# A change to a kernel

A Trainium2 kernel in Tile for eight cores. Each change is traced through the code before it is run; then its result is given, and at the end why.

## The inputs

From the reference program:

~~~python
kernel_name = 'mk_macaron_d2_jaxref_r4_8c5c6d'
~~~

The reference program's inputs, by name, type and shape, before any split over the cores:

~~~text
L0_attn_x: bfloat16 [8, 512, 256]
L0_attn_wq: bfloat16 [256, 256]
L0_attn_wk: bfloat16 [256, 256]
L0_attn_wv: bfloat16 [256, 256]
L0_attn_in_proj_w: bfloat16 [768, 256]
L0_attn_in_proj_b: bfloat16 [768]
L0_attn_out_w: bfloat16 [256, 256]
L0_attn_out_b: bfloat16 [256]
L0_ffn_Wg: bfloat16 [256, 8]
L0_ffn_W1: bfloat16 [8, 256, 1024]
L0_ffn_b1: bfloat16 [8, 1024]
L0_ffn_W2: bfloat16 [8, 1024, 256]
L0_ffn_b2: bfloat16 [8, 256]
L1_attn_w_q: bfloat16 [16, 256, 64]
L1_attn_w_k: bfloat16 [16, 256, 64]
L1_attn_w_v: bfloat16 [16, 256, 64]
L1_attn_w_o: bfloat16 [1024, 256]
L1_ffn_gate_w: bfloat16 [16, 256]
L1_ffn_w1: bfloat16 [16, 256, 128]
L1_ffn_w2: bfloat16 [16, 128, 256]
L1_ffn_w3: bfloat16 [16, 256, 128]
L1_ffn_ws1: bfloat16 [256, 256]
L1_ffn_ws2: bfloat16 [256, 256]
L1_ffn_ws3: bfloat16 [256, 256]
~~~

## The kernel

This version passes the check below.

~~~python
import numpy as np
from concourse import mybir
import concourse.bass as bass
F32 = mybir.dt.float32
F16 = mybir.dt.float16
BF = mybir.dt.bfloat16
ALU = mybir.AluOpType
ACTF = mybir.ActivationFunctionType
AX = mybir.AxisListType
PE = mybir.EngineType.PE
def input_shard_spec():
    return {"L0_attn_x": (("core_a", "core_b", "hbm"), None, None)}
def _tables():
    i = np.arange(128, dtype=np.float32)
    theta = (np.float32(10000.0) ** (np.float32(-2.0) * (i - np.float32(1.0)) / np.float32(256))).astype(np.float32)
    ang = (theta[:, None] * np.arange(512, dtype=np.float32)[None, :]).astype(np.float32)
    cos = np.cos(ang.astype(np.float64)).astype(np.float32)
    sin = np.sin(ang.astype(np.float64)).astype(np.float32)
    r, c = np.arange(64), np.arange(128)
    big = np.float32(-60000.0)
    pA, mA = np.zeros((128, 2, 128), np.float32), np.zeros((128, 2, 128), np.float32)
    for t in range(2):
        seg = c[None, :] - 64 * t == r[:, None]
        pA[0:64, t] = pA[64:128, t] = (seg & (r[:, None] > 0)) | ((c[None, :] >= 64 * (t + 1)) & (r[:, None] == 0))
        mA[0:64, t] = mA[64:128, t] = (seg & (r[:, None] < 63)) | ((c[None, :] < 64 * t) & (r[:, None] == 63))
    pB = np.where((r[:, None] == 0) | (r[:, None] > r[None, :]), big, 0.0).astype(np.float32)
    mB = np.where((r[:, None] == 63) | (r[None, :] > r[:, None]), big, 0.0).astype(np.float32)
    pB, mB = np.concatenate([pB, pB], 0), np.concatenate([mB, mB], 0)
    return cos, sin, np.eye(128, dtype=np.float32), pA.reshape(128, 256), pB, mA.reshape(128, 256), mB
class K:
    def __init__(self, tc, ins, outs):
        self.tc, self.nc, self.ins, self.out = tc, tc.nc, ins, outs[0]
    def load_first(self):
        nc, cp, ins = self.nc, self.cp, self.ins
        x_in = ins["L0_attn_x"]
        xbf = self.xp.tile([128, 4, 256], BF, name="xbf")
        for i in range(4):
            nc.sync.dma_start(out=xbf[:, i, :], in_=x_in[0, i * 128:(i + 1) * 128, :])
        nc.scalar.preload_act_table(ACTF.Gelu)
        cos, sin, eye, pA, pB, mA, mB = _tables()
        c = np.arange(128)
        self.t = {}
        for n, arr in (("eye", eye), ("cos", cos), ("sin", sin), ("pA", pA), ("pB", pB), ("mA", mA), ("mB", mB),
                       ("hm", (c[:, None] // 32 % 2 == np.arange(2)[None, :])), ("msel", (c[:, None, None] % 64 == 32 * np.arange(2)[None, :, None]) & (np.ones((1, 1, 128)) > 0)), ("blk", (c[:, None] // 16 == c[None, :] // 16)), ("sel8", (c[:, None] == 16 * np.arange(8)[None, :]))):
            self.t[n] = nc.inline_tensor(np.ascontiguousarray(arr.astype(np.float32)), name="t_" + n)
        self.idh = cp.tile([128, 128], F16, name="idh")
        self.idb = cp.tile([128, 128], BF, name="idb")
        self.id8 = cp.tile([8, 8], F32, name="id8")
        self.blk = cp.tile([128, 128], BF, name="blk")
        self.sel8 = cp.tile([128, 8], F32, name="sel8")
        nc.gpsimd.dma_start(out=self.idh[:], in_=self.t["eye"][:])
        nc.gpsimd.dma_start(out=self.idb[:], in_=self.t["eye"][:])
        self.wg = cp.tile([128, 2, 8], BF, name="wg")
        nc.scalar.dma_start(out=self.wg[:], in_=ins["L0_ffn_Wg"].rearrange("(k p) e -> p k e", p=128))
        b1n = self.xp.tile([64, 128], BF, name="b1n")
        nc.scalar.dma_start(out=b1n[:], in_=ins["L0_ffn_b1"].rearrange("e (m f) -> (e m) f", f=128))
        nc.scalar.dma_start(out=self.id8[:], in_=self.t["eye"][0:8, 0:8])
        nc.gpsimd.dma_start(out=self.blk[:], in_=self.t["blk"][:])
        nc.scalar.dma_start(out=self.sel8[:], in_=self.t["sel8"][:])
        self.mhalf = cp.tile([128, 4], F32, name="mhalf")
        nc.vector.memset(self.mhalf[:], -0.5)
        self.ones_b = cp.tile([128, 128], BF, name="ones_b")
        nc.vector.memset(self.ones_b[:], 1.0)
        self.ones_f = cp.tile([128, 128], F32, name="ones_f")
        nc.vector.memset(self.ones_f[:], 1.0)
        self.w1 = self.bw.tile([128, 8, 2, 1024], BF, name="w1", tag="w1")
        self.w2 = self.bw.tile([128, 8, 8, 256], BF, name="w2", tag="w2")
        self.b2 = cp.tile([8, 256], BF, name="b2")
        for e in range(8):
            nc.sync.dma_start(out=self.w1[:, e], in_=ins["L0_ffn_W1"][e].rearrange("(k p) f -> p k f", p=128))
        nc.sync.dma_start(out=self.b2[:], in_=ins["L0_ffn_b2"][:, :])
        self.x = cp.tile([128, 4, 256], F32, name="x")
        for i in range(4):
            nc.vector.tensor_copy(self.x[:, i, :], xbf[:, i, :])
        self.b1T = cp.tile([128, 64], F32, name="b1T")
        ps = self.pt.tile([128, 1024], BF, name="psb1", tag="T")
        nc.tensor.transpose(ps[:, 0:64], b1n[:], self.idb[0:64, 0:64])
        nc.vector.tensor_copy(self.b1T[:], ps[:, 0:64])
    def load_dma2(self):
        nc, cp, ins = self.nc, self.cp, self.ins
        self.cos = cp.tile([128, 512], F32, name="cos")
        self.sin = cp.tile([128, 512], F32, name="sin")
        self.pA = cp.tile([128, 2, 128], BF, name="pA")
        self.pB = cp.tile([128, 64], BF, name="pB")
        self.mA = cp.tile([128, 2, 128], BF, name="mA")
        self.mB = cp.tile([128, 64], BF, name="mB")
        nc.sync.dma_start(out=self.cos[:], in_=self.t["cos"][:])
        nc.sync.dma_start(out=self.sin[:], in_=self.t["sin"][:])
        nc.gpsimd.dma_start(out=self.pA[:], in_=self.t["pA"].rearrange("p (s c) -> p s c", s=2))
        nc.gpsimd.dma_start(out=self.pB[:], in_=self.t["pB"][:])
        nc.gpsimd.dma_start(out=self.mA[:], in_=self.t["mA"].rearrange("p (s c) -> p s c", s=2))
        nc.gpsimd.dma_start(out=self.mB[:], in_=self.t["mB"][:])
        self.va = cp.tile([128, 4, 16, 32], F16, name="va")
        nc.vector.memset(self.va[:], 0.0)
        self.hm = cp.tile([128, 2], F32, name="hm")
        nc.gpsimd.dma_start(out=self.hm[:], in_=self.t["hm"][:])
        self.msel = cp.tile([128, 2, 128], F16, name="msel")
        nc.gpsimd.dma_start(out=self.msel[:], in_=self.t["msel"][:])
        self.wn = wn = {}
        for n in ("wq", "wk", "wv"):
            wn[n] = self.sp.tile([128, 2, 256], BF, name="n" + n)
            nc.sync.dma_start(out=wn[n][:], in_=ins["L0_attn_" + n].rearrange("(p two) i -> p two i", two=2))
        self.ipn = self.sp.tile([128, 6, 256], BF, name="ipn")
        nc.sync.dma_start(out=self.ipn[:], in_=ins["L0_attn_in_proj_w"].rearrange("(m p) i -> p m i", p=128))
        self.own = self.sp.tile([128, 2, 256], BF, name="own")
        nc.sync.dma_start(out=self.own[:], in_=ins["L0_attn_out_w"].rearrange("(m p) i -> p m i", p=128))
        self.bb = self.sp.tile([128, 2, 4], BF, name="bb")
        nc.gpsimd.memset(self.bb[:], 0.0)
        for qi in range(2):
            src = ins["L0_attn_in_proj_b"][qi * 256:(qi + 1) * 256].rearrange("(g h d) -> h d g", g=4, h=4)
            for h in range(4):
                nc.sync.dma_start(out=self.bb[h * 32:h * 32 + 16, qi, :], in_=src[h])
        self.vb = cp.tile([1, 256], BF, name="vb")
        nc.sync.dma_start(out=self.vb[:], in_=ins["L0_attn_in_proj_b"][512:768].unsqueeze(0))
        self.ob = cp.tile([1, 256], BF, name="ob")
        nc.sync.dma_start(out=self.ob[:], in_=ins["L0_attn_out_b"][:].unsqueeze(0))
        for e in range(8):
            nc.sync.dma_start(out=self.w2[:, e], in_=ins["L0_ffn_W2"][e].rearrange("(m p) d -> p m d", p=128))
        self.gwn = self.sp.tile([16, 256], BF, name="gwn")
        nc.sync.dma_start(out=self.gwn[:], in_=ins["L1_ffn_gate_w"][:, :])
        c = np.arange(128)
        selL = np.zeros((128, 4, 64), np.float32)
        selB = np.zeros((128, 4, 128), np.float32)
        for s_ in range(4):
            selL[:, s_, s_::4] = 1.0
            selB[s_, s_, 0:64] = 1.0
            selB[64 + s_, s_, 64:128] = 1.0
        tl = nc.inline_tensor(selL.reshape(128, 256), name="t_selL")
        tb = nc.inline_tensor(selB.reshape(128, 512), name="t_selB")
        self.selL = cp.tile([128, 4, 64], BF, name="selL")
        self.selB = cp.tile([128, 4, 128], BF, name="selB")
        nc.gpsimd.dma_start(out=self.selL[:], in_=tl.rearrange("p (s c) -> p s c", s=4))
        nc.gpsimd.dma_start(out=self.selB[:], in_=tb.rearrange("p (s c) -> p s c", s=4))
    def load_ffn1(self):
        nc, ins = self.nc, self.ins
        F = self.bw.tile([128, 16384], BF, name="fw", tag="w1")
        self.f1 = F[:, 0:4096].rearrange("p (e k f) -> p e k f", k=2, f=128)
        self.f3 = F[:, 4096:8192].rearrange("p (e k f) -> p e k f", k=2, f=128)
        self.f2 = F[:, 8192:12288].rearrange("p (e d) -> p e d", d=256)
        self.s1, self.s3, self.s2 = (F[:, 12288 + 512 * i:12800 + 512 * i].rearrange("p (k f) -> p k f", k=2) for i in range(3))
        for t, n in ((self.s1, "ws1"), (self.s3, "ws3"), (self.s2, "ws2")):
            nc.sync.dma_start(out=t, in_=ins["L1_ffn_" + n].rearrange("(k p) f -> p k f", p=128))
        for e4 in range(4):
            sl = slice(4 * e4, 4 * e4 + 4)
            for t, n in ((self.f1, "w1"), (self.f3, "w3")):
                for dk in range(2):
                    nc.sync.dma_start(out=t[:, sl, dk, :], in_=ins["L1_ffn_" + n][sl, dk * 128:(dk + 1) * 128, :].rearrange("e p f -> p e f"))
            nc.sync.dma_start(out=self.f2[:, sl], in_=ins["L1_ffn_w2"][sl].rearrange("e p d -> p e d"))
    def load_attn1(self):
        nc, ins = self.nc, self.ins
        A = self.bw.tile([128, 16384], BF, name="aww", tag="w2")
        self.aw = {}
        for i, n in enumerate(("q", "k", "v")):
            t = A[:, 2048 * i:2048 * (i + 1)].rearrange("p (k h c) -> p k h c", k=2, c=64)
            for dk in range(2):
                nc.sync.dma_start(out=t[:, dk], in_=ins["L1_attn_w_" + n][:, dk * 128:(dk + 1) * 128, :].rearrange("h p c -> p h c"))
            self.aw[n] = t
        self.awo = A[:, 6144:8192].rearrange("p (k d) -> p k d", d=256)
        nc.sync.dma_start(out=self.awo, in_=ins["L1_attn_w_o"].rearrange("(k p) d -> p k d", p=128))
    def prep_attn0(self):
        nc, cp = self.nc, self.cp
        self.wT = {}
        owp = self.sp.tile([128, 2, 16, 32], BF, name="owp")
        nc.vector.memset(owp[:], 0.0)
        nc.gpsimd.tensor_copy(owp[:, :, :, 0:16], self.own.rearrange("p m (h d) -> p m h d", d=16)[:])
        for n in ("wq", "wk", "wv"):
            ps = self.pt.tile([128, 2, 2, 128], BF, name="psw", tag="T")
            for dk in range(2):
                for eo in range(2):
                    nc.tensor.transpose(ps[:, dk, eo, :], self.wn[n][:, eo, dk * 128:(dk + 1) * 128], self.idb[:])
            t = cp.tile([128, 2, 2, 128], BF, name="T" + n)
            nc.vector.tensor_copy(t[:], ps[:])
            self.wT[n] = t
            yield
        for qi, n in enumerate(("q", "k")):
            t = cp.tile([128, 2, 16, 32], BF, name="ip" + n)
            nc.vector.memset(t[:], 0.0)
            ps = self.pt.tile([128, 2, 2, 128], BF, name="psw", tag="T")
            for eo in range(2):
                for m in range(2):
                    nc.tensor.transpose(ps[:, eo, m, :], self.ipn[:, 2 * qi + m, eo::2], self.idb[:])
            nc.vector.tensor_scalar(out=t[:, :, :, 0:16], in0=ps.rearrange("p e m (h d) -> p e (m h) d", d=16)[:],
                                    scalar1=0.25 if n == "q" else 1.0, scalar2=None, op0=ALU.mult)
            self.wT["ip" + n] = t
            yield
        t = cp.tile([128, 2, 256], BF, name="ipv")
        ps = self.pt.tile([128, 2, 2, 128], BF, name="psw", tag="T")
        for eo in range(2):
            for m in range(2):
                nc.tensor.transpose(ps[:, eo, m, :], self.ipn[:, 4 + m, eo::2], self.idb[:])
        nc.vector.tensor_copy(t[:], ps.rearrange("p e m o -> p e (m o)")[:])
        self.wT["ipv"] = t
        yield
        t = cp.tile([128, 4, 256], BF, name="owT")
        ps = self.pt.tile([128, 4, 2, 128], BF, name="psw2", tag="T")
        for g in range(4):
            for m in range(2):
                nc.tensor.transpose(ps[:, g, m, :], owp.rearrange("p m h d -> p m (h d)")[:, m, g * 128:(g + 1) * 128], self.idb[:])
        nc.vector.tensor_copy(t[:], ps.rearrange("p g m o -> p g (m o)")[:])
        self.wT["ow"] = t
        yield
        self.bq = cp.tile([128, 4], F32, name="bq")
        self.bk = cp.tile([128, 4], F32, name="bk")
        nc.vector.tensor_scalar(out=self.bq[:], in0=self.bb[:, 0, :], scalar1=0.25, scalar2=None, op0=ALU.mult)
        nc.vector.tensor_copy(self.bk[:], self.bb[:, 1, :])
        self.gwT = cp.tile([128, 2, 16], BF, name="gwT")
        ps = self.pt.tile([128, 2, 16], BF, name="psg", tag="T")
        for dk in range(2):
            nc.tensor.transpose(ps[:, dk, :], self.gwn[:, dk * 128:(dk + 1) * 128], self.idb[0:16, 0:16])
        nc.vector.tensor_copy(self.gwT[:], ps[:])
    def ln_hl(self, lo=True, keep=False):
        nc, sp = self.nc, self.sp
        xn = sp.tile([128, 4, 256], F32, name="xn", tag="xn")
        xh = sp.tile([128, 4, 256], F16, name="xh", tag="xh")
        xhT = sp.tile([128, 2, 512], F16, name="xhT", tag="xhT")
        st = sp.tile([128, 4, 6], F32, name="st", tag="st")
        mv = sp.tile([128, 4, 2], F32, name="mv", tag="mv")
        ve = sp.tile([128, 4], F32, name="ve", tag="ve")
        rs = sp.tile([128, 4], F32, name="rs", tag="rs")
        nb = sp.tile([128, 4], F32, name="nb", tag="nb")
        if lo:
            xl = sp.tile([128, 4, 256], F16, name="xl", tag="xl")
            xlT = sp.tile([128, 2, 512], F16, name="xlT", tag="xlT")
        for i in range(4):
            h = slice(i, i + 1)
            nc.vector.bn_stats(out=st[:, i, :], in_=self.x[:, i, :])
            nc.vector.bn_aggr(out=mv[:, i, :], in_=st[:, i, :])
            nc.vector.tensor_scalar(out=ve[:, h], in0=mv[:, i, 1:2], scalar1=1e-5, scalar2=None, op0=ALU.add)
            nc.gpsimd.tensor_tensor(out=rs[:, h], in0=ve[:, h], in1=self.mhalf[:, h], op=ALU.pow)
        for i in range(4):
            h = slice(i, i + 1)
            nc.vector.tensor_scalar(out=xh[:, i, :], in0=self.x[:, i, :], scalar1=mv[:, i, 0:1], scalar2=rs[:, h],
                                    op0=ALU.subtract, op1=ALU.mult)
            ps = self.pt.tile([128, 2, 128], F16, name="psxh", tag="T")
            for dk in range(2):
                nc.tensor.transpose(ps[:, dk, :], xh[:, i, dk * 128:(dk + 1) * 128], self.idh[:])
            (nc.scalar.copy if i % 2 == 0 else nc.vector.tensor_copy)(xhT[:, :, i * 128:(i + 1) * 128], ps[:])
            if lo or keep:
                nc.vector.scalar_tensor_tensor(out=nb[:, h], in0=mv[:, i, 0:1], scalar=-1.0, in1=rs[:, h], op0=ALU.mult, op1=ALU.mult)
                nc.scalar.activation(xn[:, i, :], self.x[:, i, :], ACTF.Identity, scale=rs[:, h], bias=nb[:, h])
        if lo:
            for i in range(4):
                nc.vector.tensor_tensor(out=xl[:, i, :], in0=xn[:, i, :], in1=xh[:, i, :], op=ALU.subtract)
                ps = self.pt.tile([128, 2, 128], F16, name="psxl", tag="T")
                for dk in range(2):
                    nc.tensor.transpose(ps[:, dk, :], xl[:, i, dk * 128:(dk + 1) * 128], self.idh[:])
                nc.scalar.copy(xlT[:, :, i * 128:(i + 1) * 128], ps[:])
            return xhT, xlT
        return xn, xhT
    def topk(self, xhT, xlT, res):
        nc, sp, tc = self.nc, self.sp, self.tc
        pk = self.pk
        zl = pk.tile([8, 512], F32, name="zl", tag="K")
        n = 0
        for src in (xhT, xlT):
            for dk in range(2):
                nc.tensor.matmul(zl[:], lhsT=self.wg[:, dk, :], rhs=src[:, dk, :], start=n == 0, stop=n == 3)
                n += 1
        ST = sp.tile([8, 512], F32, name="ST", tag="ST")
        nc.scalar.activation(ST[:], zl[:], ACTF.Tanh, scale=0.5)
        nc.vector.tensor_scalar(out=ST[:], in0=ST[:], scalar1=0.5, scalar2=0.5, op0=ALU.mult, op1=ALU.add)
        Sm = sp.tile([128, 32], F32, name="Sm", tag="Sm")
        nc.scalar.dma_start(out=Sm[:], in_=ST.rearrange("e (c j) -> e c j", j=32)[:])
        ev = self.ev
        with tc.collective(replica_groups=[list(range(8))], shared_outs=[ev[:]], sems=1) as cc:
            (recv,) = cc.sems
            inc = cc.remote_dma_broadcast_einops(ev[:], Sm[:], remote_sem=recv, repeat="R p f -> S p R f")
            cc.wait_inc(recv, inc, acquire=[ev[:]])
        yield
        Sp = pk.tile([128, 4, 8], F32, name="Sp", tag="K")
        for i in range(4):
            nc.tensor.transpose(Sp[:, i, :], ST[:, i * 128:(i + 1) * 128], self.id8[:])
        S = sp.tile([128, 4, 8], F32, name="S", tag="S")
        nc.vector.tensor_copy(S[:], Sp[:])
        thr = sp.tile([128, 1], F32, name="thr", tag="thr")
        nc.vector.memset(thr[:], 0.5)
        evf = ev.rearrange("p r j -> p (r j)")
        yield
        NIT = 24
        for it in range(NIT):
            cmp = sp.tile([128, 256], BF, name="cmp", tag="cmp")
            cn = sp.tile([128, 1], BF, name="cn", tag="cn")
            with nc.allow_low_precision(reason="counts up to 256 are exact"):
                nc.vector.tensor_scalar(out=cmp[:], in0=evf[:], scalar1=thr[:, 0:1], scalar2=None, op0=ALU.is_ge, op1=ALU.add, accum_out=cn[:])
            tot = pk.tile([128, 1], F32, name="tot", tag="K")
            nc.tensor.matmul(tot[:], lhsT=self.blk[:], rhs=cn[:], start=True, stop=True)
            u = sp.tile([128, 1], F32, name="u", tag="u")
            last = it == NIT - 1
            s = 2.0 ** -(it + 2) if not last else 2.0 ** -(it + 1)
            nc.vector.tensor_scalar(out=u[:], in0=tot[:], scalar1=1023.5, scalar2=2.0 * s if not last else s, op0=ALU.is_ge, op1=ALU.mult)
            nc.vector.scalar_tensor_tensor(out=thr[:], in0=u[:], scalar=-s, in1=thr[:], op0=ALU.add, op1=ALU.add)
            yield
        t8 = sp.tile([128, 8], F32, name="t8", tag="t8")
        nc.vector.tensor_scalar(out=t8[:], in0=self.sel8[:], scalar1=thr[:, 0:1], scalar2=None, op0=ALU.mult)
        tb = pk.tile([128, 8], F32, name="tb", tag="K")
        nc.tensor.matmul(tb[:], lhsT=self.ones_f[:], rhs=t8[:], start=True, stop=True)
        tbs = sp.tile([128, 8], F32, name="tbs", tag="tbs")
        nc.vector.tensor_copy(tbs[:], tb[:])
        coef = sp.tile([128, 4, 8], F32, name="coef", tag="coef")
        nc.vector.tensor_tensor(out=coef[:], in0=S[:], in1=tbs.unsqueeze(1).to_broadcast([128, 4, 8]), op=ALU.is_ge)
        nc.vector.scalar_tensor_tensor(out=coef[:], in0=coef[:], scalar=0.5, in1=S[:], op0=ALU.mult, op1=ALU.mult)
        coefh = sp.tile([128, 4, 8], F16, name="coefh", tag="coefh")
        nc.vector.tensor_copy(coefh[:], coef[:])
        yield
        ctp = pk.tile([8, 4, 128], F16, name="ctp", tag="K")
        for i in range(4):
            nc.tensor.transpose(ctp[:, i, :], coefh[:, i, :], self.idh[:])
        cT = sp.tile([8, 4, 128], F16, name="cT", tag="cT")
        nc.vector.tensor_copy(cT[:], ctp[:])
        res["coef"], res["cT"] = coef, cT
        yield
    def ffn0(self, first):
        nc, sp, tc = self.nc, self.sp, self.tc
        with tc.psum_pool(name="pt", bufs=2, reuse_waits="tile") as self.pt, tc.psum_pool(name="pk", bufs=1, reuse_waits="tile") as self.pk, \
                tc.psum_pool(name="ph", bufs=3, reuse_waits="tile") as ph, tc.psum_pool(name="po", bufs=2, reuse_waits="tile") as po:
            if first:
                self.load_first()
            else:
                tc.keep_in_program_order(nc.scalar.preload_act_table(ACTF.Gelu))
            xhT, xlT = self.ln_hl()
            if first:
                self.load_dma2()
            res = {}
            tk = self.topk(xhT, xlT, res)
            hs = []
            blk = 0
            prep = self.prep_attn0() if first else None
            def w2tile(i):
                psb = self.pk.tile([128, 256], F32, name="psb", tag="K")
                nc.tensor.matmul(psb[:], lhsT=res["cT"][:, i, :], rhs=self.b2[:], start=True, stop=True)
                for e in range(8):
                    ps = (po.tile([128, 256], F32, name="pso", tag="O") if e % 2 else ph.tile([128, 256], F32, name="pso", tag="H"))
                    for m in range(8):
                        nc.tensor.matmul(ps[:], lhsT=hs[e][:, m, i * 128:(i + 1) * 128], rhs=self.w2[:, e, m, :], start=m == 0, stop=m == 7)
                    if e == 0:
                        nc.vector.tensor_tensor(out=self.x[:, i, :], in0=psb[:], in1=self.x[:, i, :], op=ALU.add)
                    nc.vector.scalar_tensor_tensor(out=self.x[:, i, :], in0=ps[:], scalar=res["coef"][:, i, e:e + 1], in1=self.x[:, i, :],
                                                   op0=ALU.mult, op1=ALU.add)
            with tc.manual_schedule(engines={PE}):
                for e in range(8):
                    h = self.hp.tile([128, 8, 512], BF, name="h%d" % e)
                    for m in range(8):
                        ps = ph.tile([128, 512], F32, name="psh", tag="H")
                        for dk in range(2):
                            nc.tensor.matmul(ps[:], lhsT=self.w1[:, e, dk, m * 128:(m + 1) * 128], rhs=xhT[:, dk, :], start=dk == 0, stop=dk == 1)
                        nc.scalar.activation(h[:, m, :], ps[:], ACTF.Gelu, bias=self.b1T[:, e * 8 + m:e * 8 + m + 1])
                        blk += 1
                        if blk in (2, 8) or (blk >= 15 and blk % 2):
                            next(tk, None)
                        if first and blk >= 40 and blk % 3 == 0:
                            next(prep, None)
                    hs.append(h)
                for _ in tk:
                    pass
                if first:
                    for _ in prep:
                        pass
                else:
                    self.load_ffn1()
                w2tile(0)
            for i in range(1, 4):
                w2tile(i)
    def attn0(self):
        nc, sp, ap, tc = self.nc, self.sp, self.ap, self.tc
        NLE = "natural_log_exp_and_others"
        with tc.psum_pool(name="pt", bufs=2, reuse_waits="tile") as self.pt, tc.psum_pool(name="pr", bufs=3, reuse_waits="tile") as pr:
            tc.keep_in_program_order(nc.scalar.preload_act_table_set(NLE))
            xhT, xlT = self.ln_hl()
            y = {}
            va = self.va
            with tc.manual_schedule(engines={PE, mybir.EngineType.Pool, mybir.EngineType.Activation}):
                for n in ("wq", "wk"):
                    ps = pr.tile([128, 2, 512], F32, name="psr", tag="R")
                    for eo in range(2):
                        c = 0
                        for src in (xhT, xlT):
                            for dk in range(2):
                                nc.tensor.matmul(ps[:, eo, :], lhsT=self.wT[n][:, dk, eo, :], rhs=src[:, dk, :], start=c == 0, stop=c == 3)
                                c += 1
                    t1 = ap.tile([128, 2, 512], F32, name="t1", tag="t1")
                    t2 = ap.tile([128, 2, 512], F32, name="t2", tag="t2")
                    yh = ap.tile([128, 2, 512], BF, name="yh" + n, tag="yh" + n)
                    yf = ap.tile([128, 2, 512], F32, name="yf", tag="yf" + n)
                    yl = ap.tile([128, 2, 512], BF, name="yl" + n, tag="yl" + n)
                    for eo in range(2):
                        nc.vector.tensor_tensor(out=t1[:, eo, :], in0=ps[:, eo, :], in1=self.cos[:], op=ALU.mult)
                        nc.vector.tensor_tensor(out=t2[:, eo, :], in0=ps[:, 1 - eo, :], in1=self.sin[:], op=ALU.mult)
                        op = ALU.add if eo == 0 else ALU.subtract
                        nc.vector.tensor_tensor(out=yf[:, eo, :], in0=t1[:, eo, :], in1=t2[:, eo, :], op=op)
                        nc.scalar.copy(yh[:, eo, :], yf[:, eo, :])
                        nc.gpsimd.tensor_tensor(out=yl[:, eo, :], in0=yf[:, eo, :], in1=yh[:, eo, :], op=ALU.subtract)
                    y[n] = (yh, yl)
                ps = pr.tile([128, 2, 512], F32, name="psr", tag="R")
                for eo in range(2):
                    for dk in range(2):
                        nc.tensor.matmul(ps[:, eo, :], lhsT=self.wT["wv"][:, dk, eo, :], rhs=xhT[:, dk, :], start=dk == 0, stop=dk == 1)
                vf = ap.tile([128, 2, 512], F32, name="vf", tag="vf")
                v1 = ap.tile([128, 2, 512], F32, name="v1", tag="v1")
                v2 = ap.tile([128, 2, 512], F32, name="v2", tag="v2")
                yv = ap.tile([128, 2, 512], F16, name="yv", tag="yv")
                nc.scalar.copy(vf[:], ps[:])
                for eo in range(2):
                    nc.gpsimd.tensor_tensor(out=v1[:, eo, :], in0=vf[:, eo, :], in1=self.cos[:], op=ALU.mult)
                    nc.gpsimd.tensor_tensor(out=v2[:, eo, :], in0=vf[:, 1 - eo, :], in1=self.sin[:], op=ALU.mult)
                    nc.gpsimd.tensor_tensor(out=yv[:, eo, :], in0=v1[:, eo, :], in1=v2[:, eo, :], op=ALU.add if eo == 0 else ALU.subtract)
            y["wv"] = (yv,)
        with tc.psum_pool(name="pa", bufs=3, reuse_waits="tile") as pa, tc.psum_pool(name="pb2", bufs=1, reuse_waits="tile") as pb:
            T4 = lambda n, dt=F16: ap.tile([128, 4, 512], dt, name=n)
            kh, kl = T4("kh"), T4("kl")
            qh = [T4("qh%d" % x) for x in range(2)]
            ql = [T4("ql%d" % x) for x in range(2)]
            mT = T4("mT")
            oT = T4("oT")
            Ms = [ap.tile([128, 4, 128], F16, name="M%d" % k) for k in range(2)]
            for k in range(2):
                nc.gpsimd.memset(Ms[k][:], 0.0)
            def inproj(g):
                for n, src, bias in (("q", "wq", self.bq), ("k", "wk", self.bk)):
                    w = self.wT["ip" + n].rearrange("p e h d -> p e (h d)")
                    ps = pb.tile([128, 512], F32, name="psq", tag="po" if n == "q" else "pl")
                    c = 0
                    for s in y[src]:
                        for eo in range(2):
                            nc.tensor.matmul(ps[:], lhsT=w[:, eo, g * 128:(g + 1) * 128], rhs=s[:, eo, :], start=c == 0, stop=c == 3)
                            c += 1
                    if n == "k":
                        nc.scalar.activation(kh[:, g, :], ps[:], ACTF.Identity, bias=bias[:, g:g + 1])
                        nc.vector.scalar_tensor_tensor(out=kl[:, g, :], in0=ps[:], scalar=bias[:, g:g + 1], in1=kh[:, g, :], op0=ALU.add, op1=ALU.subtract)
                    else:
                        th = ap.tile([128, 512], F16, name="th", tag="th%d" % (g % 2))
                        tl = ap.tile([128, 512], F16, name="tl", tag="tl%d" % (g % 2))
                        nc.scalar.activation(th[:], ps[:], ACTF.Identity, bias=bias[:, g:g + 1])
                        for x in range(2):
                            nc.vector.tensor_scalar(out=qh[x][:, g, :], in0=th[:], scalar1=self.hm[:, x:x + 1], scalar2=None, op0=ALU.mult)
                        nc.vector.scalar_tensor_tensor(out=tl[:], in0=ps[:], scalar=bias[:, g:g + 1], in1=th[:], op0=ALU.add, op1=ALU.subtract)
                        for x in range(2):
                            nc.gpsimd.tensor_scalar(out=ql[x][:, g, :], in0=tl[:], scalar1=self.hm[:, x:x + 1], scalar2=None, op0=ALU.mult)
            def vproj():
                for i in range(4):
                    ps = pb.tile([128, 256], F32, name="psv", tag=("po", "pl")[i % 2])
                    for eo in range(2):
                        nc.tensor.matmul(ps[:], lhsT=y["wv"][0][:, eo, i * 128:(i + 1) * 128], rhs=self.wT["ipv"][:, eo, :], start=eo == 0, stop=False)
                    nc.tensor.matmul(ps[:], lhsT=self.ones_b[0:1, :], rhs=self.vb[:], start=False, stop=True)
                    nc.vector.tensor_copy(va[:, i, :, 0:16], ps.rearrange("p (h d) -> p h d", d=16)[:])
            def mtile(g, i, x):
                N = (i + 1) * 128
                ps = pa.tile([128, 2, 512], F32, name="psm", tag="A")
                for a in range(2):
                    r = slice(64 * a, 64 * a + 64)
                    nc.tensor.matmul(ps[:, a, 0:N], lhsT=qh[x][r, g, i * 128:(i + 1) * 128], rhs=kh[r, g, 0:N], start=True, stop=True)
                for t in range(2):
                    for a in range(2):
                        r = slice(64 * a, 64 * a + 64)
                        c0 = i * 128 + 64 * t
                        nc.tensor.matmul(ps[:, a, c0:c0 + 64], lhsT=self.mA[r, t, :], rhs=self.mB[r, :], start=False, stop=True, skip_group_check=True)
                c0 = 32 * x
                nc.vector.tensor_reduce(out=Ms[g % 2][:, i, c0:c0 + 65:64], in_=ps[:, :, 0:N], axis=AX.X, op=ALU.max, negate=True)
                if i == 3 and x == 1:
                    pend_end.append([g, 2])
            def maxend(g):
                mt = pa.tile([128, 2, 1024], F16, name="mt", tag="A")
                for i in range(4):
                    nc.tensor.transpose(mt[:, 0, i * 128:(i + 1) * 128], Ms[g % 2][:, i, :], self.idh[:])
                nc.scalar.copy(mT[:, g, :], mt[:, 0, 0:512])
            acc = {}
            def pv(g, kt, Ps):
                q0 = kt * 128
                if kt == 0:
                    acc[g] = (pb.tile([128, 512], F32, name="po", tag="po"), pb.tile([128, 512], F32, name="pl", tag="pl"))
                po, pl = acc[g]
                for t, lh in ((po, None), (pl, self.ones_b[:, 0:32])):
                    for j in range(4):
                        r = slice(32 * j, 32 * j + 32)
                        nc.tensor.matmul(t[r, q0:512], lhsT=va[:, kt, g * 4 + j, :] if lh is None else lh, rhs=Ps[j % 2][:, j // 2, q0:512],
                                         start=kt == 0, stop=kt == 3, tile_position=(0, 32 * j), skip_group_check=True)
                if kt == 3:
                    R = ap.tile([128, 512], F32, name="R", tag="t1")
                    nc.scalar.activation(R[:], pl[:], ACTF.Ln)
                    nc.scalar.activation(R[:], R[:], ACTF.Exp, scale=-1.0)
                    nc.vector.tensor_tensor(out=oT[:, g, :], in0=po[:], in1=R[:], op=ALU.mult)
            def ptile(g, kt, jj):
                q0 = kt * 128
                ps = pa.tile([128, 2, 512], F32, name="pss", tag="A")
                for n, (kt_, qt_) in enumerate(((kh, qh[jj]), (kl, qh[jj]), (kh, ql[jj]), (None, mT))):
                    for a in range(2):
                        r = slice(64 * a, 64 * a + 64)
                        nc.tensor.matmul(ps[:, a, q0:512], lhsT=self.msel[r, jj, :] if kt_ is None else kt_[r, g, q0:q0 + 128], rhs=qt_[r, g, q0:512],
                                         start=n == 0, stop=n == 3)
                for t in range(2):
                    for a in range(2):
                        r = slice(64 * a, 64 * a + 64)
                        c0 = q0 + 64 * t
                        nc.tensor.matmul(ps[:, a, c0:c0 + 64], lhsT=self.pA[r, t, :], rhs=self.pB[r, :], start=False, stop=True, skip_group_check=True)
                P = self.Pp.tile([128, 2, 512], BF, name="P", tag="P")
                nc.scalar.activation(P[:, :, q0:512], ps[:, :, q0:512], ACTF.Exp)
                return P
            pend_end = []
            mlist = [(g, i, jj) for g in range(4) for i in range(4) for jj in range(2)]
            plist = [(g, kt, jj) for g in range(4) for kt in range(4) for jj in range(2)]
            def nextm():
                if mlist:
                    mtile(*mlist.pop(0))
                for e in pend_end:
                    e[1] -= 1
                if pend_end and (pend_end[0][1] <= 0):
                    maxend(pend_end.pop(0)[0])
            with tc.manual_schedule(engines={PE}):
                inproj(0)
                for n in range(12):
                    if n in (3, 6, 9):
                        inproj(n // 3)
                    if n == 10:
                        vproj()
                    nextm()
                prev, cur = None, []
                for n, (g, kt, jj) in enumerate(plist):
                    cur.append(ptile(g, kt, jj))
                    nextm()
                    if jj == 1:
                        if prev is not None:
                            pv(*prev)
                        prev, cur = (g, kt, cur), []
                pv(*prev)
        with tc.psum_pool(name="pz", bufs=2, reuse_waits="tile") as pz:
            for i in range(4):
                ps = pz.tile([128, 256], F32, name="psx", tag="Z")
                for g in range(4):
                    nc.tensor.matmul(ps[:], lhsT=oT[:, g, i * 128:(i + 1) * 128], rhs=self.wT["ow"][:, g, :], start=g == 0, stop=False)
                nc.tensor.matmul(ps[:], lhsT=self.ones_b[0:1, :], rhs=self.ob[:], start=False, stop=True)
                nc.vector.tensor_tensor(out=self.x[:, i, :], in0=ps[:], in1=self.x[:, i, :], op=ALU.add)
    def ffn1(self):
        nc, sp, fp, tc = self.nc, self.sp, self.fp, self.tc
        with tc.psum_pool(name="pt", bufs=2, reuse_waits="tile") as self.pt, tc.psum_pool(name="pf", bufs=2, reuse_waits="tile") as pf, \
                tc.psum_pool(name="py", bufs=1, reuse_waits="tile") as py:
            self.ffn1_body(pf, py)
    def ffn1_body(self, pf, py):
        nc, sp, fp, tc = self.nc, self.sp, self.fp, self.tc
        tc.keep_in_program_order(nc.scalar.preload_act_table(ACTF.Exp))
        _, xT = self.ln_hl(lo=False)
        zl = self.pt.tile([128, 4, 16], F32, name="zl1", tag="T")
        for i in range(4):
            for dk in range(2):
                nc.tensor.matmul(zl[:, i, :], lhsT=xT[:, dk, i * 128:(i + 1) * 128], rhs=self.gwT[:, dk, :], start=dk == 0, stop=dk == 1)
        T = lambda n, sh=[128, 4, 16], dt=F32: sp.tile(sh, dt, name=n, tag=n)
        nm = T("g_nm", [128, 4])
        nc.vector.tensor_reduce(out=nm[:], in_=zl[:], axis=AX.X, op=ALU.max)
        ze = T("g_ze")
        nc.vector.tensor_tensor(out=ze[:], in0=zl[:], in1=nm.unsqueeze(2).to_broadcast([128, 4, 16]), op=ALU.subtract)
        nc.scalar.activation(ze[:], ze[:], ACTF.Exp)
        sm = T("g_sm", [128, 4])
        nc.vector.tensor_reduce(out=sm[:], in_=ze[:], axis=AX.X, op=ALU.add)
        nc.vector.reciprocal(sm[:], sm[:])
        sc = T("g_sc")
        nc.vector.tensor_tensor(out=sc[:], in0=ze[:], in1=sm.unsqueeze(2).to_broadcast([128, 4, 16]), op=ALU.mult)
        gs = T("g_gs", [128, 16])
        nc.vector.tensor_reduce(out=gs[:], in_=sc.rearrange("p i (g k) -> p (i g) k", k=4)[:], axis=AX.X, op=ALU.max)
        g4 = gs.rearrange("p (i g) -> p i g", g=4)
        gr = T("g_gr", [128, 4, 4, 4])
        nc.vector.tensor_tensor(out=gr[:], in0=g4.unsqueeze(2).to_broadcast([128, 4, 4, 4]), in1=g4.unsqueeze(3).to_broadcast([128, 4, 4, 4]), op=ALU.is_gt)
        gc = T("g_gc", [128, 16])
        nc.vector.tensor_reduce(out=gc[:], in_=gr.rearrange("p i a b -> p (i a) b")[:], axis=AX.X, op=ALU.add)
        nc.vector.tensor_scalar(out=gc[:], in0=gc[:], scalar1=1.5, scalar2=None, op0=ALU.is_lt)
        ms = T("g_ms")
        nc.vector.tensor_tensor(out=ms.rearrange("p i (g k) -> p (i g) k", k=4)[:], in0=sc.rearrange("p i (g k) -> p (i g) k", k=4)[:],
                                in1=gc.unsqueeze(2).to_broadcast([128, 16, 4]), op=ALU.mult)
        t8 = T("g_t8", [128, 4, 8])
        for i in range(4):
            nc.vector.max(out=t8[:, i, :], in_=ms[:, i, :])
        mk = T("g_mk")
        nc.vector.tensor_tensor(out=mk[:], in0=ms[:], in1=t8[:, :, 3:4].to_broadcast([128, 4, 16]), op=ALU.is_ge)
        cb = T("g_cb", [128, 4, 16], BF)
        nc.vector.tensor_tensor(out=cb[:], in0=ms[:], in1=mk[:], op=ALU.mult)
        ctp = self.pt.tile([16, 4, 128], BF, name="ctp1", tag="T")
        for i in range(4):
            nc.tensor.transpose(ctp[:, i, :], cb[:, i, :], self.idb[:])
        cT = T("g_cT", [16, 512], BF)
        nc.vector.tensor_copy(cT[:], ctp.rearrange("e i t -> e (i t)")[:])
        cd = self.dp.tile([16, 512], BF, name="cd", tag="cd")
        nc.sync.dma_start(out=cd[:], in_=cT[:])
        cbc = self.cbp.tile([128, 16, 512], BF, name="cbc", tag="cbc")
        for e in range(16):
            nc.sync.dma_start(out=cbc[:, e, :], in_=cd[e:e + 1, :].to_broadcast([128, 512]))
        ypa = py.tile([128, 2, 512], F32, name="ypa", tag="Y")
        order = [("s", 0), ("s", 1)] + [("e", e) for e in range(16)]
        def second(n, a2, w2):
            for i in range(4):
                nc.tensor.matmul(ypa[:, i // 2, (i % 2) * 256:(i % 2) * 256 + 256], lhsT=a2[:, i * 128:(i + 1) * 128], rhs=w2,
                                 start=n == 0 and i % 2 == 0, stop=n == len(order) - 1, skip_group_check=True)
        pend = []
        for n, (kind, e) in enumerate(order):
            p1 = pf.tile([128, 512], F32, name="p1", tag="P1")
            p3 = pf.tile([128, 512], F32, name="p3", tag="P3")
            for dk in range(2):
                w = self.s1[:, dk, e * 128:(e + 1) * 128] if kind == "s" else self.f1[:, e, dk, :]
                nc.tensor.matmul(p1[:], lhsT=w, rhs=xT[:, dk, :], start=dk == 0, stop=dk == 1)
            for dk in range(2):
                w = self.s3[:, dk, e * 128:(e + 1) * 128] if kind == "s" else self.f3[:, e, dk, :]
                nc.tensor.matmul(p3[:], lhsT=w, rhs=xT[:, dk, :], start=dk == 0, stop=dk == 1)
            sg = fp.tile([128, 512], BF, name="sg", tag="sg")
            nc.scalar.activation(sg[:], p1[:], ACTF.Silu)
            a = fp.tile([128, 512], BF, name="a", tag="a")
            nc.vector.tensor_tensor(out=a[:], in0=p3[:], in1=sg[:], op=ALU.mult)
            if kind == "e":
                a2 = fp.tile([128, 512], BF, name="a2", tag="a2")
                (nc.gpsimd if e % 4 else nc.vector).tensor_tensor(out=a2[:], in0=a[:], in1=cbc[:, e, :], op=ALU.mult)
                pend.append((n, a2, self.f2[:, e, :]))
            else:
                pend.append((n, a, self.s2[:, e, :]))
            if len(pend) > 4:
                second(*pend.pop(0))
        for p in pend:
            second(*p)
        nc.vector.scalar_tensor_tensor(out=self.x.rearrange("p (a b) d -> p a (b d)", a=2)[:], in0=ypa[:], scalar=0.5,
                                       in1=self.x.rearrange("p (a b) d -> p a (b d)", a=2)[:], op0=ALU.mult, op1=ALU.add)
    def attn1(self):
        nc, sp, ap, tc = self.nc, self.sp, self.ap, self.tc
        with tc.psum_pool(name="pt", bufs=2, reuse_waits="tile") as self.pt, tc.psum_pool(name="pq", bufs=4, reuse_waits="tile") as pq:
            tc.keep_in_program_order(nc.scalar.preload_act_table(ACTF.Exp))
            xn, xT = self.ln_hl(lo=False, keep=True)
            nc.gpsimd.tensor_tensor(out=self.x[:], in0=self.x[:], in1=xn[:], op=ALU.add)
            qk = {n: ap.tile([128, 8, 512], BF, name="a1" + n, tag="a1" + n) for n in ("q", "k")}
            for m in range(8):
                for n in ("q", "k"):
                    w = self.aw[n].rearrange("p k h c -> p k (h c)")
                    ps = pq.tile([128, 512], F32, name="psq1", tag="Q")
                    for dk in range(2):
                        nc.tensor.matmul(ps[:], lhsT=w[:, dk, m * 128:(m + 1) * 128], rhs=xT[:, dk, :], start=dk == 0, stop=dk == 1)
                    (nc.vector.tensor_copy if n == "q" else nc.scalar.copy)(qk[n][:, m, :], ps[:])
            v = ap.tile([128, 4, 1024], BF, name="a1v", tag="a1v")
            w = self.aw["v"].rearrange("p k h c -> p k (h c)")
            for c in range(2):
                for i in range(4):
                    ps = pq.tile([128, 512], F32, name="psv1", tag="Q")
                    for dk in range(2):
                        nc.tensor.matmul(ps[:], lhsT=xT[:, dk, i * 128:(i + 1) * 128], rhs=w[:, dk, c * 512:(c + 1) * 512], start=dk == 0, stop=dk == 1)
                    nc.vector.tensor_copy(v[:, i, c * 512:(c + 1) * 512], ps[:])
        zT = ap.tile([128, 8, 512], BF, name="zT", tag="zT")
        zu = zT
        with tc.psum_pool(name="pa", bufs=2, reuse_waits="tile") as pa, tc.psum_pool(name="pb", bufs=1, reuse_waits="tile") as pb, \
                tc.psum_pool(name="pz", bufs=2, reuse_waits="tile") as pz:
            pls = [pb.tile([128, 512], F32, name="pl%d" % hf, tag="pl%d" % hf) for hf in range(2)]
            pos = {}
            def pv(hp, kt, P):
                if kt == 0:
                    pos[hp] = pz.tile([128, 512], F32, name="po1", tag="po")
                for t in (0, 1):
                    for j in range(2):
                        r = slice(64 * j, 64 * j + 64)
                        h = hp * 2 + j
                        if t == 0:
                            nc.tensor.matmul(pos[hp][r, :], lhsT=v[:, kt, h * 64:(h + 1) * 64], rhs=P[:, j, :], start=kt == 0, stop=kt == 3,
                                             tile_position=(0, 64 * j), skip_group_check=True)
                        else:
                            nc.tensor.matmul(pls[hp // 4][r, :], lhsT=self.selL[:, hp % 4, :], rhs=P[:, j, :], start=kt == 0 and hp % 4 == 0,
                                             stop=kt == 3 and hp % 4 == 3, tile_position=(0, 64 * j), skip_group_check=True)
                if kt == 3:
                    nc.vector.tensor_copy(zu[:, hp, :], pos[hp][:])
            def norm(hf):
                R = ap.tile([128, 512], F32, name="R", tag="R")
                nc.vector.reciprocal(R[:], pls[hf][:])
                Rb = ap.tile([128, 512], BF, name="Rb", tag="Rb")
                nc.vector.tensor_copy(Rb[:], R[:])
                for s4 in range(4):
                    hp = hf * 4 + s4
                    ps = pz.tile([128, 512], F32, name="prb", tag="po")
                    nc.tensor.matmul(ps[:], lhsT=self.selB[:, s4, :], rhs=Rb[:], start=True, stop=True)
                    nc.vector.tensor_tensor(out=zT[:, hp, :], in0=ps[:], in1=zu[:, hp, :], op=ALU.mult)
            prev = None
            for hp in range(8):
                for kt in range(4):
                    ps = pa.tile([128, 2, 512], F32, name="pss1", tag="A")
                    for j in range(2):
                        r = slice(64 * j, 64 * j + 64)
                        nc.tensor.matmul(ps[:, j, :], lhsT=qk["k"][r, hp, kt * 128:(kt + 1) * 128], rhs=qk["q"][r, hp, :], start=True, stop=True)
                    P = self.Pp.tile([128, 2, 512], BF, name="P", tag="P")
                    nc.scalar.activation(P[:], ps[:], ACTF.Exp, scale=0.125)
                    if prev is not None:
                        pv(*prev)
                        if prev[0] == 4 and prev[1] == 1:
                            norm(0)
                    prev = (hp, kt, P)
            pv(*prev)
            norm(1)
        with tc.psum_pool(name="pz2", bufs=2, reuse_waits="tile") as pz:
            for i in range(4):
                ps = pz.tile([128, 256], F32, name="psz", tag="Z")
                for m in range(8):
                    nc.tensor.matmul(ps[:], lhsT=zT[:, m, i * 128:(i + 1) * 128], rhs=self.awo[:, m, :], start=m == 0, stop=m == 7)
                nc.vector.tensor_tensor(out=self.x[:, i, :], in0=ps[:], in1=self.x[:, i, :], op=ALU.add)
    def run(self):
        tc, nc = self.tc, self.nc
        with tc.sbuf_pool(name="cp", bufs=1) as self.cp, tc.sbuf_pool(name="sp", bufs=1) as self.sp, \
                tc.tile_pool(name="dp", bufs=1, space=bass.MemoryType.DRAM) as self.dp:
            self.ev = self.cp.tile([128, 8, 32], F32, name="ev")
            with tc.sbuf_pool(name="bw", bufs=1, reuse_waits="tile") as self.bw:
                self.layers()
    def layers(self):
            tc, nc = self.tc, self.nc
            if True:
                with tc.sbuf_pool(name="hp", bufs=1) as self.hp, tc.sbuf_pool(name="xp", bufs=1) as self.xp:
                    self.ffn0(True)
                with tc.sbuf_pool(name="ap0", bufs=1, reuse_waits="tile") as self.ap, tc.sbuf_pool(name="Pp0", bufs=4, reuse_waits="tile") as self.Pp:
                    self.attn0()
            with tc.sbuf_pool(name="hp2", bufs=1, reuse_waits="tile") as self.hp:
                self.ffn0(False)
            with tc.sbuf_pool(name="cb", bufs=1, reuse_waits="tile") as self.cbp, tc.sbuf_pool(name="fp", bufs=6, reuse_waits="tile") as self.fp:
                self.ffn1()
                self.load_attn1()
            with tc.sbuf_pool(name="ap1", bufs=1, reuse_waits="tile") as self.ap, tc.sbuf_pool(name="Pp1", bufs=3, reuse_waits="tile") as self.Pp:
                self.attn1()
            with tc.sbuf_pool(name="cb2", bufs=1, reuse_waits="tile") as self.cbp, tc.sbuf_pool(name="fp2", bufs=6, reuse_waits="tile") as self.fp:
                self.ffn1()
            with tc.sbuf_pool(name="og", bufs=1) as op:
                xo = op.tile([128, 1024], BF, name="xo")
                nc.vector.tensor_copy(xo[:], self.x.rearrange("p i d -> p (i d)")[:])
                every = op.tile([128, 8, 1024], BF, name="every")
                with tc.collective(replica_groups=[list(range(8))], shared_outs=[every[:]], sems=1) as cc:
                    (recv,) = cc.sems
                    inc = cc.remote_dma_broadcast_einops(every[:], xo[:], remote_sem=recv, repeat="R p f -> S p R f")
                    cc.wait_inc(recv, inc, acquire=[every[:]])
                for r in range(8):
                    nc.sync.dma_start(out=self.out[r].rearrange("(i p) d -> p i d", p=128), in_=every[:, r, :].rearrange("p (i d) -> p i d", d=256))
def kernel(tc, ins, outs):
    K(tc, ins, outs).run()
~~~

## The check

Each version is built for the chip and then run in the instruction-level simulator with its race detector on. The run must end, and the outputs must be finite and agree with the reference within bounds. A version can fail by a data race, a semaphore race, a deadlock, NaN or inf, wrong values, a read of memory that it has not written, or a refusal by the build. The simulator fills memory that was never written with NaN and refuses most reads of bytes that still belong to an earlier tile. Tile gives a tile its slot at its first write; tiles of one tag take their slots in the order in which the code first writes them, while other ready work may be reordered; a deadlock over slots is found when the kernel is built.

## Change 1, to the kernel above

~~~diff
--- before.py
+++ after.py
@@ -41,7 +41,7 @@
         c = np.arange(128)
         self.t = {}
         for n, arr in (("eye", eye), ("cos", cos), ("sin", sin), ("pA", pA), ("pB", pB), ("mA", mA), ("mB", mB),
-                       ("hm", (c[:, None] // 32 % 2 == np.arange(2)[None, :])), ("msel", (c[:, None, None] % 64 == 32 * np.arange(2)[None, :, None]) & (np.ones((1, 1, 128)) > 0)), ("blk", (c[:, None] // 16 == c[None, :] // 16)), ("sel8", (c[:, None] == 16 * np.arange(8)[None, :]))):
+                       ("krow", (c[:, None] % 32 == 16)), ("hm", (c[:, None] // 32 % 2 == np.arange(2)[None, :])), ("blk", (c[:, None] // 16 == c[None, :] // 16)), ("sel8", (c[:, None] == 16 * np.arange(8)[None, :]))):
             self.t[n] = nc.inline_tensor(np.ascontiguousarray(arr.astype(np.float32)), name="t_" + n)
         self.idh = cp.tile([128, 128], F16, name="idh")
         self.idb = cp.tile([128, 128], BF, name="idb")
@@ -94,8 +94,8 @@
         nc.vector.memset(self.va[:], 0.0)
         self.hm = cp.tile([128, 2], F32, name="hm")
         nc.gpsimd.dma_start(out=self.hm[:], in_=self.t["hm"][:])
-        self.msel = cp.tile([128, 2, 128], F16, name="msel")
-        nc.gpsimd.dma_start(out=self.msel[:], in_=self.t["msel"][:])
+        self.krow = cp.tile([128, 1], F32, name="krow")
+        nc.gpsimd.dma_start(out=self.krow[:], in_=self.t["krow"][:])
         self.wn = wn = {}
         for n in ("wq", "wk", "wv"):
             wn[n] = self.sp.tile([128, 2, 256], BF, name="n" + n)
@@ -202,7 +202,7 @@
         self.bq = cp.tile([128, 4], F32, name="bq")
         self.bk = cp.tile([128, 4], F32, name="bk")
         nc.vector.tensor_scalar(out=self.bq[:], in0=self.bb[:, 0, :], scalar1=0.25, scalar2=None, op0=ALU.mult)
-        nc.vector.tensor_copy(self.bk[:], self.bb[:, 1, :])
+        nc.vector.tensor_scalar(out=self.bk[:], in0=self.bb[:, 1, :], scalar1=self.krow[:, 0:1], scalar2=None, op0=ALU.add)
         self.gwT = cp.tile([128, 2, 16], BF, name="gwT")
         ps = self.pt.tile([128, 2, 16], BF, name="psg", tag="T")
         for dk in range(2):
@@ -409,7 +409,6 @@
             kh, kl = T4("kh"), T4("kl")
             qh = [T4("qh%d" % x) for x in range(2)]
             ql = [T4("ql%d" % x) for x in range(2)]
-            mT = T4("mT")
             oT = T4("oT")
             Ms = [ap.tile([128, 4, 128], F16, name="M%d" % k) for k in range(2)]
             for k in range(2):
@@ -434,7 +433,7 @@
                             nc.vector.tensor_scalar(out=qh[x][:, g, :], in0=th[:], scalar1=self.hm[:, x:x + 1], scalar2=None, op0=ALU.mult)
                         nc.vector.scalar_tensor_tensor(out=tl[:], in0=ps[:], scalar=bias[:, g:g + 1], in1=th[:], op0=ALU.add, op1=ALU.subtract)
                         for x in range(2):
-                            nc.gpsimd.tensor_scalar(out=ql[x][:, g, :], in0=tl[:], scalar1=self.hm[:, x:x + 1], scalar2=None, op0=ALU.mult)
+                            nc.vector.tensor_scalar(out=ql[x][:, g, :], in0=tl[:], scalar1=self.hm[:, x:x + 1], scalar2=None, op0=ALU.mult)
             def vproj():
                 for i in range(4):
                     ps = pb.tile([128, 256], F32, name="psv", tag=("po", "pl")[i % 2])
@@ -453,7 +452,7 @@
                         r = slice(64 * a, 64 * a + 64)
                         c0 = i * 128 + 64 * t
                         nc.tensor.matmul(ps[:, a, c0:c0 + 64], lhsT=self.mA[r, t, :], rhs=self.mB[r, :], start=False, stop=True, skip_group_check=True)
-                c0 = 32 * x
+                c0 = 32 * x + 16
                 nc.vector.tensor_reduce(out=Ms[g % 2][:, i, c0:c0 + 65:64], in_=ps[:, :, 0:N], axis=AX.X, op=ALU.max, negate=True)
                 if i == 3 and x == 1:
                     pend_end.append([g, 2])
@@ -461,7 +460,8 @@
                 mt = pa.tile([128, 2, 1024], F16, name="mt", tag="A")
                 for i in range(4):
                     nc.tensor.transpose(mt[:, 0, i * 128:(i + 1) * 128], Ms[g % 2][:, i, :], self.idh[:])
-                nc.scalar.copy(mT[:, g, :], mt[:, 0, 0:512])
+                for x in range(2):
+                    nc.vector.scalar_tensor_tensor(out=ql[x][:, g, :], in0=mt[:, 0, 0:512], scalar=self.hm[:, x:x + 1], in1=ql[x][:, g, :], op0=ALU.mult, op1=ALU.add)
             acc = {}
             def pv(g, kt, Ps):
                 q0 = kt * 128
@@ -481,11 +481,11 @@
             def ptile(g, kt, jj):
                 q0 = kt * 128
                 ps = pa.tile([128, 2, 512], F32, name="pss", tag="A")
-                for n, (kt_, qt_) in enumerate(((kh, qh[jj]), (kl, qh[jj]), (kh, ql[jj]), (None, mT))):
+                for n, (kt_, qt_) in enumerate(((kh, qh[jj]), (kl, qh[jj]), (kh, ql[jj]))):
                     for a in range(2):
                         r = slice(64 * a, 64 * a + 64)
-                        nc.tensor.matmul(ps[:, a, q0:512], lhsT=self.msel[r, jj, :] if kt_ is None else kt_[r, g, q0:q0 + 128], rhs=qt_[r, g, q0:512],
-                                         start=n == 0, stop=n == 3)
+                        nc.tensor.matmul(ps[:, a, q0:512], lhsT=kt_[r, g, q0:q0 + 128], rhs=qt_[r, g, q0:512],
+                                         start=n == 0, stop=n == 2)
                 for t in range(2):
                     for a in range(2):
                         r = slice(64 * a, 64 * a + 64)
@@ -506,10 +506,10 @@
                     maxend(pend_end.pop(0)[0])
             with tc.manual_schedule(engines={PE}):
                 inproj(0)
-                for n in range(12):
-                    if n in (3, 6, 9):
-                        inproj(n // 3)
-                    if n == 10:
+                for n in range(10):
+                    if n in (2, 4, 6):
+                        inproj(n // 2)
+                    if n == 8:
                         vproj()
                     nextm()
                 prev, cur = None, []
~~~

### Trace

1. Hunks in order.
 - Constant table: `msel` goes; `krow`, shape (128,1), is 1 where `c % 32 == 16`.
 - `load_dma2`: tile `krow` [128,1] F32 in `cp` and its gpsimd DMA replace `msel`.
 - `prep_attn0`: `bk` becomes `bb[:,1,:] + krow`.
 - `attn0`: tile `mT` is removed.
 - `inproj`: the two `ql` writes move from Pool to Vector.
 - `mtile`: column `c0 = 32*x + 16`, so `Ms` columns 16/80 and 48/112.
 - `maxend`: the ACT copy to `mT` becomes two Vector `scalar_tensor_tensor` writes into `ql[x][:, g, :]`, reading `mt` (tag "A").
 - `ptile`: three products instead of four, with `stop=n == 2`.
 - Prelude: 10 trips, `inproj` at 2, 4, 6 and `vproj` at 8.

2. `krow` load. The boolean array has shape (128,1) and passes through `arr.astype(np.float32)`, like `hm` with (128,2). The DMA into `self.krow[:]` is F32 to F32 and shape-equal. It is written in `load_dma2`, before `topk` and `prep_attn0` are stepped, so the writer precedes the reader under that name. `msel` had one consumer, in `ptile`, and that line is gone.

3. `bk`. `self.bb` is [128,2,4], memset to 0, then rows `h*32 : h*32+16` are loaded. Row 32h+16 is therefore 0 in all four columns. After the add, `bk` is 1 at rows 16, 48, 80, 112 and equals the old value elsewhere, since `krow` is 0 there. A [P,1] F32 pointer scalar with a BF input is a legal Vector form; the Trainium skill's Vector page says such a scalar is read at its own dtype.

4. Is row 16 of every head otherwise empty in k? `ip` weights: `nc.vector.memset(t[:], 0.0)`, then only `t[:, :, :, 0:16]` is written. So `ps` row 32j+16 is 0. `kh` = 0 + 1 = 1, exact in F16. `kl` = (0 + 1) − 1 = 0. The row is 1 in `kh` and 0 in `kl`.

5. And in q? `bq` comes from `bb[:,0,:]` times 0.25, with no `krow`. Row 32j+16 gives `th` = 0, `qh[x]` = 0, `tl` = 0, `ql[x]` = 0. So `mtile`, which multiplies only `qh` by `kh`, gets 0 × 1 from that row and its maxima do not change.

6. Placement of the maxima. `tensor_reduce` over `ps[:, :, 0:N]` gives two values per partition, a = 0, 1. x=0: slice 16:81:64, columns 16 and 80. x=1: slice 48:113:64, columns 48 and 112, inside 128. After the transpose the partition is 64a + 32x + 16. Head rows for (a, x) start at 64a + 32x, because `hm` selects `c // 32 % 2 == x`. The value lands on the unit row of its own head. The other `Ms` columns stay at 0 from the gpsimd memset.

7. `maxend` arithmetic. `out = mt * hm[:, x] + ql[x]`. For x=0, rows 16 and 80 receive −max and rows 48 and 112 are multiplied by 0; x=1 is the reverse. All `mt` values are finite, so the masked product is 0. `Ms` was F16 and `mT` was F16; adding to 0 in an F16 `ql` loses nothing more than the old path did. Elsewhere `ql` gains 0.

8. Legality of that instruction. `mt` is in PSUM, `ql` in SBUF: one PSUM tensor input, within the limit of at most one that the Trainium skill's PSUM page gives. F16 PSUM reads at element alignment are allowed, and the output is SBUF. Input and output are the same access pattern of `ql`, element for element, so there is no shifted overlap. Both operands start at partition 0.

9. `ptile` sum. kh·qh + kl·qh + kh·ql: on row 16 these are 1·0, 0·0 and 1·(−max). Formerly `msel[r, jj, :]` added the same −max from `mT`. Is it counted twice? `ql[jj]` holds only heads of parity jj, and for slice `r` of 64 rows only one head's unit row is nonzero. Once. The mask matmuls with `start=False` follow as before, and n=0 still opens each bank `a`.

10. When is −max added? Each g has 8 mtiles; at the eighth, `pend_end.append([g, 2])` runs and the same `nextm` lowers it to 1. The next call lowers it to 0, so `maxend(g)` falls on call 8g+9.
 - g=0: call 9, prelude n=8, before the first `ptile`.
 - g=1: call 17, seven calls after the prelude's 10, loop n=6; `ptile` for g=1 begins at n=8.
 - g=2: call 25, n=14, before 16.
 - g=3: call 33, n=22, before 24; `mlist` is empty but the countdown still runs.
 Every add precedes its readers in program order, so the read-after-write is traced.

11. Projection order. `inproj(1)` at n=2, while g=1 mtiles start at call 9; `inproj(2)` at n=4, needed at call 17; `inproj(3)` at n=6, needed at call 25. Each base `ql[x][:, g, :]` write covers all 128 rows and 512 columns before `maxend(g)` reads it. `vproj` at n=8 precedes the first `pv`, loop n=3.

12. `Ms` reuse. `mtile(2,0,0)` is call 17 and writes `Ms[0]`; `maxend(0)` read it at call 9. `mtile(3,0,0)` is call 25; `maxend(1)` ran at call 17. The write-after-read is seen by the dependency tracking.

13. Slots and a possible cycle. `pa` holds 3 tiles of 2 banks and `pb` two of one: 8 banks, unchanged. `mt` occupies an "A" slot and is now released by two Vector instructions. They need `mt` and the earlier Vector write of `ql`, which needs `tl` from `inproj(g)`, already issued on PE. If tracking covers the whole `ql` tile, the add for g=1 waits on earlier PE reads of g=0, which do not depend on a later tile. The "th"/"tl" tags alternate by `g % 2`; `th` for g=2 waits on Vector and ACT work of g=0 that depends only on `inproj(0)`. No cycle forms. The "po"/"pl" order is inproj, vproj, acc, each drained by its evacuating reads.

14. Moving `ql` to Vector leaves ordering with Tile: `tl` is written on Vector, read on Vector, and the same-engine dependency is traced. Space falls: `msel` and `mT` are gone, and `krow` is 4 bytes per partition.

15. Weighing. No fault was found. The riskiest new access is the in-place add into `ql` for g=3, closed by `maxend` at n=22 against the first g=3 `ptile` at n=24. The riskiest value is the unit row, closed by `t[:, :, :, 0:16]` and the memset of `bb`. The forecast is that the version builds, runs to the end and agrees with the reference.

Verdict before the run: it passes the check (chance of passing: 90 in 100).

### Result

The version passed the check.

## Why change 1 passed

A near version produced NaN or inf:

~~~text
concourse.bass_interp.WorkerFailure: Worker process crashed during simulation: 1 (exit code 1), 2 (exit code 1), 3 (exit code 1), 4 (exit code 1), 5 (exit code 1), 6 (exit code 1), 7 (exit code 1), 8 (exit code 1)
Worker 1 raised bass_rust.NonfiniteError: dt.float32@pss_1569_set:[[1024, 128], [1, 1024]]_acted has 51742 nonfinite elements, 39.47601318359375%
(The other workers' errors are in this exception's `raised`, and on stderr.)
~~~

From that version to this one:

~~~diff
--- before.py
+++ after.py
@@ -453,5 +453,5 @@
                         c0 = i * 128 + 64 * t
                         nc.tensor.matmul(ps[:, a, c0:c0 + 64], lhsT=self.mA[r, t, :], rhs=self.mB[r, :], start=False, stop=True, skip_group_check=True)
-                c0 = 32 * x
+                c0 = 32 * x + 16
                 nc.vector.tensor_reduce(out=Ms[g % 2][:, i, c0:c0 + 65:64], in_=ps[:, :, 0:N], axis=AX.X, op=ALU.max, negate=True)
                 if i == 3 and x == 1:
~~~

The easiest place to break is the row on which the negated maximum lands, because `kh` is now the factor that carries it into the scores. `maxend` adds it into `ql[x][:, g, :]`, and `ptile` multiplies `ql[jj]` by `kh`. The subtraction is exact only where `kh` is 1: rows 16, 48, 80 and 112, set by `krow` through `bk`, since weights and `bb` leave them zero. `c0 = 32 * x + 16` puts the maxima in `Ms` columns 16/80 and 48/112, which the transpose turns into those rows.

The near version had `c0 = 32 * x`: columns 0/64 and 32/96, row 0 of each head, a real feature. There −max was multiplied by that key's feature 0, and the unit row carried 0, so the scores were not shifted by their maximum. The message reports 51742 nonfinite elements in `pss_1569_set` with the suffix `_acted`: 51742 of 128 × 1024 = 131072, or 39.476%. The likely instruction is `nc.scalar.activation(P[:, :, q0:512], ps[:, :, q0:512], ACTF.Exp)` overflowing.

In the kernel before the change `c0 = 32 * x` was right: `msel` held its one at `c % 64 == 32 * jj`, a separate product with `mT`. The deciding rule, that the maximum must meet a factor of one, comes from the code.

On a chip. No chip run of this version is shown, and a pass in the simulator leaves that open.

The trace in hindsight. Step 6 decided it: columns 16, 80, 48 and 112 become partitions 64a + 32x + 16, the unit row of the matching head. Steps 3 to 5 and 9 supply the rest: `kh` is 1, `kl` and the q rows are 0, and −max enters once. Recounted, `maxend` falls on calls 9, 17, 25 and 33, the last at loop n=22 before the first g=3 `ptile` at n=24, and PSUM use is 3 × 2 + 2 = 8 banks. Step 13 left open how widely `ql` is tracked; the pass shows that no cycle arose. Step 15 named the order of the last add and the unit row's value as the riskiest points, not the row on which the maxima land; the near run shows what a wrong placement does.

To carry over. When a separate selector product is folded into a spare contraction row, check that the column where the value is written, after the transpose, is exactly the row that holds the constant one in the other operand, and zero in the remaining terms.
